# Edge convolution kernel: order and lead of the sync engine's per-half loads of attribute rows, node windows and edge rows in the near path

A Trainium2 kernel in raw Bass, reviewed for correctness before it was run.

## The reference

~~~python
import numpy as np
import jax
import jax.numpy as jnp
def _softmax(x, axis=-1):
    return jax.nn.softmax(x, axis=axis)
def _gelu(x):
    return jax.nn.gelu(x, approximate=True)
def _silu(x):
    return jax.nn.silu(x)
def _sigmoid(x):
    return jax.nn.sigmoid(x)
def _layernorm(x, axis=-1, eps=1e-05):
    m = jnp.mean(x, axis=axis, keepdims=True)
    v = jnp.var(x, axis=axis, keepdims=True)
    return (x - m) / jnp.sqrt(v + eps)
def _scatter_add(tgt, idx, src, axis=0):
    return tgt.at[idx].add(src)
def _segment_sum(src, seg, n):
    return jax.ops.segment_sum(src, seg, n)
kernel_name = 'mk_gnn_preln_d1_gnn_r8_bc4d4a'
def setup_inputs(seed: int=0):
    np.random.seed(seed)
    _w = jnp.asarray
    def _rec_inputs():
        import jax
        import jax.numpy as jnp
        _gk = jax.random.key(seed)
        x = -0.0009044 + 1 * jax.random.normal(jax.random.fold_in(_gk, 1), (12500, 32), jnp.float32)
        src = jax.random.randint(jax.random.fold_in(_gk, 2), (400000,), 0, 12500, jnp.int32)
        dst = jnp.minimum((12500 * jax.random.uniform(jax.random.fold_in(_gk, 3), (400000,)) ** 2.0).astype(jnp.int32), 99999)
        _o = jnp.argsort(dst, stable=True)
        src = src[_o]
        dst = dst[_o]
        edge_attr_2 = -5.09086e-05 + 0.577461 * jax.random.normal(jax.random.fold_in(_gk, 11), (400000, 2), jnp.float32)
        return (x, src, dst, edge_attr_2)
    x, src, dst, edge_attr_2 = _rec_inputs()
    def _L0_gnn_setup():
        import jax, jax.numpy as jnp
        import numpy as np
        N_NODES = 6250
        N_EDGES = 200000
        F_IN = 32
        F_OUT = 32
        BASIS = (4, 4)
        def _tent_basis(u, n):
            centers = jnp.linspace(-1.0, 1.0, n, dtype=u.dtype)
            h = 2.0 / (n - 1)
            return jnp.maximum(0.0, 1.0 - jnp.abs(u[:, None] - centers[None, :]) / h)
        key = jax.random.key(seed)
        k1, k2, k3, k4, k5 = jax.random.split(key, 5)
        x = jax.random.normal(k1, (N_NODES, F_IN), dtype=jnp.float32)
        edge_attr = jax.random.uniform(k2, (N_EDGES, 2), dtype=jnp.float32, minval=-1.0, maxval=1.0)
        weight = jax.random.uniform(k3, (*BASIS, F_IN, F_OUT), dtype=jnp.float32, minval=-0.05, maxval=0.05)
        src = jax.random.randint(k4, (N_EDGES,), 0, N_NODES)
        tgt = jax.random.randint(k5, (N_EDGES,), 0, N_NODES)
        edge_index = jnp.stack([tgt, src], axis=0).astype(jnp.int64)
        return {'x': x, 'edge_attr': edge_attr, 'weight': weight, 'edge_index': edge_index}
    _L0_gnn_all = _L0_gnn_setup()
    _L0_gnn_in = {k: v for k, v in _L0_gnn_all.items() if k in ('weight',)}
    del _L0_gnn_all
    return {'x': x, 'src': src, 'dst': dst, 'edge_attr_2': edge_attr_2, 'L0_gnn_weight': _L0_gnn_in['weight']}
def reference(x, src, dst, edge_attr_2, L0_gnn_weight):
    import jax
    import jax.numpy as jnp
    def _L0_gnn_ref(x, edge_attr, weight, edge_index):
        import jax, jax.numpy as jnp
        import numpy as np
        N_NODES = 6250
        N_EDGES = 200000
        F_IN = 32
        F_OUT = 32
        BASIS = (4, 4)
        def _tent_basis(u, n):
            centers = jnp.linspace(-1.0, 1.0, n, dtype=u.dtype)
            h = 2.0 / (n - 1)
            return jnp.maximum(0.0, 1.0 - jnp.abs(u[:, None] - centers[None, :]) / h)
        k1, k2, f_in, f_out = weight.shape
        n_nodes = x.shape[0]
        bu = _tent_basis(edge_attr[:, 0], k1)
        bv = _tent_basis(edge_attr[:, 1], k2)
        basis = (bu[:, :, None] * bv[:, None, :]).reshape(-1, k1 * k2)
        xj = x[edge_index[1]]
        w2 = weight.reshape(k1 * k2, f_in, f_out)
        msg = basis[:, 0:1] * (xj @ w2[0])
        for k in range(1, k1 * k2):
            msg = msg + basis[:, k:k + 1] * (xj @ w2[k])
        out = jax.ops.segment_sum(msg, edge_index[0], num_segments=n_nodes)
        return out
    edge_index = jnp.stack([src, dst])
    h = jnp.maximum(_layernorm(x, axis=-1), 0.0)
    x = x + _L0_gnn_ref(h, edge_attr_2, L0_gnn_weight, edge_index)
    return x
_drawn_inputs = setup_inputs
def setup_inputs(seed=0):
    import zlib
    import numpy as np
    out = dict(_drawn_inputs(seed))
    spreads = {}
    factors = {}
    for name, (base, spread) in spreads.items():
        noise = np.random.default_rng([zlib.crc32(name.encode()), seed]).standard_normal(out[name].shape)
        drawn = base * np.exp(spread * noise) if base else spread * noise
        out[name] = jnp.asarray(drawn.astype(out[name].dtype))
    for name, factor in factors.items():
        out[name] = (out[name] * factor).astype(out[name].dtype)
    return out
~~~

## The kernel before

This version passed the check below.

~~~python
from contextlib import ExitStack
import numpy as np
import concourse.bass as bass
from concourse import mybir
F32 = mybir.dt.float32
BF16 = mybir.dt.bfloat16
I32 = mybir.dt.int32
U8 = mybir.dt.uint8
U16 = mybir.dt.uint16
ALU = mybir.AluOpType
ACT = mybir.ActivationFunctionType
AX = mybir.AxisListType
P = 128
EPS = 1e-5
def edge_conv_kernel(nc, x, src, dst, attr, weight, out):
    N, F = x.shape
    E = src.shape[0]
    KU, KV, _, FO = weight.shape
    IO = KU * FO
    YROW = KV * IO
    WIN = P // KV
    SLOPE = (KU - 1) / 2.0
    TILES = E // P
    HT = (3, 2)
    H0 = (0, 3)
    RT = sum(HT)
    ROUNDS = TILES // RT
    HALVES = 2 * ROUNDS
    RE = RT * P
    NP = 125
    EP = E // NP
    RP = EP // RE
    TP = EP // P
    NN = N // NP
    NACC = RT
    AROWS = -(-(N + P) // (4 * P)) * 4 * P
    AR = AROWS // P
    assert E == ROUNDS * RE and EP == RP * RE and N == NP * NN and NN % 4 == 0
    NBLK = NN // 4
    NPART = 3
    LAST = HALVES - 1
    ctx = ExitStack()
    with ctx:
        def sb(name, shape, dt=F32):
            return ctx.enter_context(nc.sbuf_tensor(name, shape, dt))
        def sem(name):
            return ctx.enter_context(nc.semaphore(name))
        def dram(name, shape, dt=F32):
            return nc.dram_tensor(name, shape, dt, kind="Internal").ap()
        y_d = dram("y_table", (N, YROW))
        vrow_d = dram("v_parts", (NPART, E), BF16)
        rs_d = dram("r_and_src", (ROUNDS, 3 * RE), U8)
        base_d = dram("window_base", (ROUNDS, 4), I32)
        acc_d = [dram(f"accumulator_{b}", (AROWS, FO)) for b in range(NACC)]
        tent_u = sb("tent_u", [P, TILES, KU])
        src_col = sb("src_col", [P, TILES])
        ident = sb("ident", [P, P])
        tri = sb("tri", [P, P])
        node_col = sb("node_col", [P, 1])
        cv_col = sb("cv_col", [P, 1])
        cu = sb("cu", [P, KU])
        dummy_col = sb("dummy_col", [P, 1])
        int_col = sb("int_col", [P, 2], I32)
        ones_bf = sb("ones_bf", [NPART, P], BF16)
        eps_col = sb("eps_col", [P, 1])
        ones_col = sb("ones_col", [P, 1])
        far_i = sb("far_i", [1, 1], I32)
        attr_n = sb("attr_n", [NP, EP, 2])
        src_m = sb("src_m", [P, EP], I32)
        dst_m = sb("dst_m", [P, EP], I32)
        src_n, dst_n = src_m[0:NP, :], dst_m[0:NP, :]
        src_f = sb("src_f", [NP, EP])
        r_n = sb("r_n", [NP, EP], BF16)
        rs_n = sb("rs_n", [NP, RP, 3 * RE], U8)
        parts_m = sb("parts_m", [P, 2 * EP], BF16)
        parts = parts_m[0:NP, 0:2 * NPART * RE].rearrange("p (s k e) -> p s k e", s=2, k=NPART)
        rest = sb("rest", [NP, 2, RE])
        base_i = sb("base_i", [NP, RP, 4], I32)
        base_f = sb("base_f", [NP, RP, 2])
        span = sb("span", [NP, 4])
        zero = sb("zero", [P, AR * FO // 4])
        w_sb = sb("w_sb", [P, KV, KU, FO])
        stat = sb("stat", [NP, 3, NN])
        YST = 2
        ZN = 2 * NN * F + YST * 4 * YROW
        zone = sb("zone", [P, ZN])
        x_n = zone[0:NP, 0:NN * F]
        sq_n = zone[0:NP, NN * F:2 * NN * F]
        h_t = zone[:, NN * F:NN * F + NBLK * NP].rearrange("p (b n) -> p b n", n=NP)
        y_st = zone[:, 2 * NN * F:].rearrange("p (s g c) -> p s g c", s=YST, g=4)
        CMAX = HT[0] * P
        used = [0]
        def carve(cols):
            a = zone[:, used[0]:used[0] + cols]
            used[0] += cols
            assert used[0] <= ZN
            return a
        rs = [carve(3 * RE // 4).bitcast(U8) for _ in range(2)]
        pick = [carve(CMAX) for _ in range(4)]
        same = [carve(CMAX) for _ in range(4)]
        prod = [carve(CMAX) for _ in range(2)]
        msg = [carve(HT[0] * FO) for _ in range(4)]
        summed = [carve(FO) for _ in range(2 * RT)]
        count = [carve(HT[0]) for _ in range(4)]
        moved = [carve(HT[0]) for _ in range(4)]
        row_idx = carve(2 * RT).bitcast(I32)
        shared = used[0]
        vrow = [carve(CMAX // 2).bitcast(BF16)[0:NPART, :] for _ in range(4)]
        win = [carve(IO) for _ in range(4)]
        dist = [carve(CMAX) for _ in range(2)]
        tent_v = [carve(CMAX) for _ in range(4)]
        used[0] = shared
        yg = [carve(HT[0] * YROW) for _ in range(2)]
        tent_g = [carve(HT[0] * KV) for _ in range(2)]
        minus_g = [carve(HT[0] * KV) for _ in range(2)]
        dst_idx = carve(4 * HT[0]).bitcast(I32)
        v_col = parts_m[:, :].bitcast(F32)[:, 0:TILES]
        dst_f = src_m[0:NP, :].bitcast(F32)
        dst_col = dst_m[:, 0:TILES].bitcast(F32)
        bank = [ctx.enter_context(nc.psum_tensor(f"bank{i}", [P, 512], F32)) for i in range(8)]
        def r_row(slot):
            a = slot % 2
            return rs[slot // 2][:, H0[a] * P:(H0[a] + HT[a]) * P]
        def src_row(slot, t):
            start = (H0[slot % 2] + t) * P
            return rs[slot // 2][:, RE:3 * RE].bitcast(U16)[:, start:start + P]
        ps_v = [bank[a][:, 0:HT[a] * P] for a in range(2)]
        ps_g = [bank[2 + a][:, 0:HT[a] * P] for a in range(2)]
        ps_m = [bank[4 + a][:, 0:HT[a] * FO] for a in range(2)]
        ld_x, ld_w, ld_src, ld_dst, ld_attr = (sem(f"ld_{n}") for n in ("x", "w", "src", "dst", "attr"))
        const_step, const_ready = sem("const_step"), sem("const_ready")
        ln_step, ln_done = sem("ln_step"), sem("ln_done")
        zero_ready = sem("zero_ready")
        src_cast = sem("src_cast")
        part_step, part_done = sem("part_step"), sem("part_done")
        part_out = [sem(f"part_out{i}") for i in range(2)]
        r_step, r_done, rs_cast, rs_out = sem("r_step"), sem("r_done"), sem("rs_cast"), sem("rs_out")
        base_done, base_out = sem("base_done"), sem("base_out")
        far_ps, far_ready = sem("far_ps"), sem("far_ready")
        col_ps, col_read = sem("col_ps"), sem("col_read")
        abs_u, tent_u_done = sem("abs_u"), sem("tent_u_done")
        ht_ps, ht_read = sem("ht_ps"), sem("ht_read")
        y_ps, y_copy_a, y_copy_v = sem("y_ps"), sem("y_copy_a"), sem("y_copy_v")
        y_out = [sem(f"y_out{i}") for i in range(YST)]
        s_vrow = [sem(f"v_rows_in{i}") for i in range(4)]
        s_rs = [sem(f"r_src_in{i}") for i in range(2)]
        s_win = [sem(f"window_in{i}") for i in range(4)]
        s_gat = [sem(f"gathered{i}") for i in range(2)]
        v_ps = sem("v_broadcast")
        g_ps, m_ps = sem("gather_product"), sem("message_sums")
        dist_done, tv_done = sem("dist_done"), sem("tent_v_done")
        pick_done, same_done = sem("pick_done"), sem("same_done")
        prod_done, msg_done = sem("prod_done"), sem("msg_done")
        moved_done, idx_done = sem("moved_done"), sem("idx_done")
        sum_out = sem("sum_copied")
        landed = [sem(f"landed{b}") for b in range(NACC)]
        col2_ps, col2_free, col2_read, dst_cast = (sem(n) for n in ("col2_ps", "col2_free", "col2_read", "dst_cast"))
        tg_step, yg_mult, yg_done = sem("tg_step"), sem("yg_mult"), sem("yg_done")
        didx_done = sem("didx_done")
        scatter_turn, gather_turn, rs_turn = sem("scatter_turn"), sem("gather_turn"), sem("rs_turn")
        fin_in = [sem(f"fin_in{b}") for b in range(NACC)]
        fin_add, fin_out = sem("fin_add"), sem("fin_out")
        START = [32] + [16] * (NACC - 1)
        half_cols = [slice(H0[a] * P, (H0[a] + HT[a]) * P) for a in range(2)]
        def run_steps(eng, step, lead, lag):
            head = 6
            first = head // 2
            end = ROUNDS - 2 - (ROUNDS - 2 - first) % 2
            for h in range(-lead, head):
                step(h, h % 4, h // 2)
            with eng.Fori(first, end - 1, 2) as i:
                q = eng.snap(i)
                for k in range(4):
                    step(2 * q + k, (2 * first + k) % 4, q + k // 2)
            for h in range(2 * end, LAST + lag + 1):
                step(h, h % 4, h // 2)
        def inside(h, d):
            return not isinstance(h, int) or 0 <= h + d <= LAST
        def wait_half(eng, s, h, per=1):
            if not isinstance(h, int) or h >= 0:
                eng.wait_ge(s, h * per + per)
        def wait_slot(eng, s, h, slot, ring):
            if isinstance(h, int):
                eng.wait_ge(s, 16 * (h // ring + 1))
            else:
                eng.wait_ge(s, h * (16 // ring) + (16 - (slot % ring) * (16 // ring)))
        def wait_rs(eng, q, slot):
            eng.wait_ge(s_rs[slot // 2], 16 * (q // 2 + 1) if isinstance(q, int) else q * 8 + (16 - 8 * (slot // 2)))
        def tiles_of(q, a):
            return q * RT + H0[a]
        def cut(ap, start, n):
            return ap[:, start:start + n] if isinstance(start, int) else ap[:, bass.ds(start, n)]
        def fin_buf(b):
            if b < 3:
                part = NN * F // KU
                return tent_u[0:NP, b * part:(b + 1) * part, :].rearrange("p t i -> p (t i)")
            part = NN * F // 2
            return attr_n[:, (b - 3) * part:(b - 2) * part, :].rearrange("p e c -> p (e c)")
        block = ctx.enter_context(nc.Block())
        @block.sync
        def _(sp):
            sp.dma_start(x_n, x.rearrange("(p n) f -> p (n f)", p=NP)).then_inc(ld_x, 16)
            sp.dma_start(src_n[:, :], src.rearrange("(p e) -> p e", p=NP)).then_inc(ld_src, 16)
            sp.dma_start(attr_n[:, :, :], attr.rearrange("(p e) c -> p e c", p=NP)).then_inc(ld_attr, 16)
            for g in range(4):
                for i in range(KU):
                    sp.dma_start(w_sb[g * F:(g + 1) * F, :, i, :],
                                 weight[i].rearrange("j f o -> f j o")).then_inc(ld_w, 16)
            sp.dma_start(dst_n[:, :], dst.rearrange("(p e) -> p e", p=NP)).then_inc(ld_dst, 16)
            sp.wait_ge(base_done, 1)
            sp.dma_start(base_d.rearrange("(p r) c -> p r c", p=NP), base_i[:, :, :]).then_inc(base_out, 16)
            sp.wait_ge(rs_cast, 2)
            sp.dma_start(rs_d.rearrange("(p r) c -> p r c", p=NP), rs_n[:, :, :]).then_inc(rs_out, 16)
            vrow_v = vrow_d.rearrange("k (p c e) -> p k c e", p=NP, c=RP)
            y_v = y_d.rearrange("(p n) c -> p n c", p=NP)
            def store_parts(c):
                sp.wait_ge(part_done, c + 1)
                sp.dma_start(vrow_v[:, :, c, :], parts[:, c % 2, :, :]).then_inc(part_out[c % 2], 16)
            def store_y(b):
                sp.wait_ge(y_copy_a, 2 * (b + 1))
                sp.wait_ge(y_copy_v, 2 * (b + 1))
                sp.dma_start(y_v[:, 4 * b:4 * b + 4, :], y_st[0:NP, b % YST, :, :]).then_inc(y_out[b % YST], 16)
            for b in range(NBLK):
                if b % 3 == 0 and b // 3 < RP:
                    store_parts(b // 3)
                store_y(b)
            sp.wait_ge(base_out, 16)
            sp.wait_ge(rs_out, 16)
            for i in range(2):
                sp.wait_ge(part_out[i], 16 * len(range(i, RP, 2)))
            for i in range(YST):
                sp.wait_ge(y_out[i], 16 * len(range(i, NBLK, YST)))
            sp.wait_ge(far_ready, 1)
            y_w = y_d.rearrange("n (j c) -> (n j) c", j=KV)
            def load_rs(h, slot, q):
                line = rs_d[q:q + 1, :] if isinstance(q, int) else rs_d[bass.ds(q, 1), :]
                wait_half(sp, same_done, h - 3)
                sp.sem_inc(rs_turn, 1)
                sp.dma_start(rs[slot // 2], line.to_broadcast([P, 3 * RE])).then_inc(s_rs[slot // 2], 16)
            def windows_step(base):
                def step(h, slot, q):
                    a = slot % 2
                    if a == 0:
                        lines = [base_d[q:q + 1, i:i + 1] if isinstance(q, int) else base_d[bass.ds(q, 1), i:i + 1]
                                 for i in range(2)]
                        base[:] = [sp.value_load(line, min_val=0, max_val=N - WIN) for line in lines]
                    wait_half(sp, v_ps, h - 4)
                    start = tiles_of(q, a) * P
                    sp.dma_start(vrow[slot][:, 0:HT[a] * P], cut(vrow_d, start, HT[a] * P)).then_inc(s_vrow[slot], 16)
                    wait_half(sp, g_ps, h - 4)
                    sp.dma_start(win[slot], y_w[bass.ds(base[a] * KV, P), :]).then_inc(s_win[slot], 16)
                    if a == 1:
                        load_rs(h - 1, slot, q)
                return step
            def far_step(h, slot, q):
                if slot % 2 == 0:
                    load_rs(h, slot, q)
            far = sp.value_load(far_i[0:1, 0:1], min_val=0, max_val=1)
            with sp.If(far == 0):
                run_steps(sp, windows_step([None, None]), 0, 0)
            with sp.Else():
                run_steps(sp, far_step, 0, 0)
            for b in range(NACC):
                sp.wait_ge(landed[b], START[b] + 16 * ROUNDS)
                dest = fin_buf(b)
                sp.dma_start(dest, acc_d[b][0:N, :].rearrange("(p n) f -> p (n f)", p=NP)).then_inc(fin_in[b], 16)
            sp.wait_ge(fin_add, NACC - 1)
            sp.dma_start(out.rearrange("(p n) f -> p (n f)", p=NP), fin_buf(0)).then_inc(fin_out, 16)
            sp.wait_ge(fin_out, 16)
        @block.gpsimd
        def _(pool):
            steps = [0]
            def chain(ins):
                ins.then_inc(const_step, 1)
                steps[0] += 1
                pool.wait_ge(const_step, steps[0])
            nc.gpsimd.memset(zero[:, :], 0.0).then_inc(zero_ready, 1)
            chain(nc.gpsimd.memset(ident[:, :], 0.0))
            chain(nc.gpsimd.affine_select(out=ident[:, :], in_=ident[:, :], compare_op=ALU.not_equal, fill=1.0,
                                          base=0, pattern=[[-1, P]], channel_multiplier=1))
            chain(nc.gpsimd.memset(tri[:, :], 1.0))
            chain(nc.gpsimd.affine_select(out=tri[:, :], in_=tri[:, :], compare_op=ALU.is_ge, fill=0.0,
                                          base=0, pattern=[[-1, P]], channel_multiplier=1))
            chain(nc.gpsimd.memset(ones_bf[:, :], 1.0))
            chain(nc.gpsimd.iota(int_col[:, 0:1], pattern=[[0, 1]], base=0, channel_multiplier=1))
            nc.gpsimd.tensor_scalar(dummy_col[:, :], int_col[:, 0:1], float(N), None, ALU.add).then_inc(const_ready, 1)
            pool.dma_start(acc_d[0][0:N, :].rearrange("(p n) f -> p (n f)", p=NP),
                         x.rearrange("(p n) f -> p (n f)", p=NP)).then_inc(landed[0], 16)
            pool.wait_ge(zero_ready, 1)
            rest_rows = AROWS - N
            zp = max(d for d in range(1, P + 1) if rest_rows % d == 0)
            pool.dma_start(acc_d[0][N:AROWS, :].rearrange("(p n) f -> p (n f)", p=zp),
                         zero[0:zp, 0:rest_rows // zp * FO]).then_inc(landed[0], 16)
            zsrc = zero[:, :].unsqueeze(1).to_broadcast([P, 4, AR * FO // 4])
            for b in range(1, NACC):
                pool.dma_start(acc_d[b].rearrange("(p k n) f -> p k (n f)", p=P, k=4), zsrc)\
                  .then_inc(landed[b], 16)
            pool.wait_ge(r_done, 1)
            nc.gpsimd.tensor_copy(rs_n[:, :, 0:RE], r_n[:, :].rearrange("p (r e) -> p r e", r=RP)).then_inc(rs_cast, 1)
            pool.wait_ge(ld_attr, 16)
            n = [0]
            def link(ins):
                ins.then_inc(part_step, 1)
                n[0] += 1
                pool.wait_ge(part_step, n[0])
            for c in range(RP):
                s = c % 2
                if c >= 2:
                    pool.wait_ge(part_out[s], 16 * (c // 2))
                e = slice(c * RE, (c + 1) * RE)
                v = attr_n[:, e, 1]
                link(nc.gpsimd.tensor_copy(parts[:, s, 0, :], v))
                link(nc.gpsimd.tensor_tensor(rest[:, 0, :], v, parts[:, s, 0, :], ALU.subtract))
                link(nc.gpsimd.tensor_copy(parts[:, s, 1, :], rest[:, 0, :]))
                nc.gpsimd.tensor_tensor(parts[:, s, 2, :], rest[:, 0, :], parts[:, s, 1, :], ALU.subtract)\
                  .then_inc(part_done, 1)
                pool.wait_ge(part_done, c + 1)
            for i in range(YST):
                pool.wait_ge(y_out[i], 16 * len(range(i, NBLK, YST)))
            pool.wait_ge(far_ready, 1)
            def scatter(h, slot, q):
                a = slot % 2
                wait_half(pool, sum_out, h)
                wait_half(pool, idx_done, h)
                for b in range(H0[a], H0[a] + HT[a]):
                    pool.wait_ge(landed[b], q * 16 + START[b])
                pool.sem_inc(scatter_turn, 1)
                for t in range(HT[a]):
                    b = H0[a] + t
                    k = (slot // 2) * RT + b
                    idx = row_idx[:, k:k + 1]
                    pool.indirect_dma_start(acc_d[b], bass.IndirectOffsetOnAxis(ap=idx, axis=0),
                                            summed[k], None,
                                            compute_op=ALU.add).then_inc(landed[b], 16)
            def gather_scatter(h, slot, q):
                if inside(h, 2):
                    a = slot % 2
                    slot2 = (slot + 2) % 4
                    wait_half(pool, yg_done, h)
                    wait_half(pool, didx_done, h + 2)
                    pool.sem_inc(gather_turn, 1)
                    for t in range(HT[a]):
                        k = slot2 * HT[0] + t
                        idx = dst_idx[:, k:k + 1]
                        pool.indirect_dma_start(yg[a][:, t * YROW:(t + 1) * YROW], None, y_d,
                                                bass.IndirectOffsetOnAxis(ap=idx, axis=0)).then_inc(s_gat[a], 16)
                if inside(h, 0):
                    scatter(h, slot, q)
            far = pool.value_load(far_i[0:1, 0:1], min_val=0, max_val=1)
            with pool.If(far == 0):
                run_steps(pool, scatter, 0, 0)
            with pool.Else():
                run_steps(pool, gather_scatter, 2, 0)
        NCB = -(-TP // 4)
        def columns(c):
            m = min(4, TP - 4 * c)
            return m
        @block.scalar
        def _(act):
            act.wait_ge(ld_src, 16)
            nc.scalar.copy(src_f[:, :], src_n[:, :]).then_inc(src_cast, 1)
            nc.scalar.copy(rs_n[:, :, RE:3 * RE].bitcast(U16), src_n[:, :].rearrange("p (r e) -> p r e", r=RP))\
              .then_inc(rs_cast, 1)
            act.wait_ge(const_ready, 2)
            for c in range(NCB):
                m = columns(c)
                act.wait_ge(col_ps, 2 * c + 1)
                dest = src_col[:, :].rearrange("p (a k) -> p k a", k=TP)[:, 4 * c:4 * c + m, :]
                nc.scalar.copy(dest, bank[6][:, 0:m * NP].rearrange("p (k a) -> p k a", k=m)).then_inc(col_read, 1)
                act.wait_ge(col_ps, 2 * c + 2)
                for i in range(KU):
                    dest = tent_u[:, :, i].rearrange("p (a k) -> p k a", k=TP)[:, 4 * c:4 * c + m, :]
                    last = nc.scalar.activation(dest, bank[7][:, 0:m * NP].rearrange("p (k a) -> p k a", k=m),
                                                ACT.Abs, bias=cu[:, i:i + 1], scale=1.0)
                last.then_inc(col_read, 1)
            act.wait_ge(col_read, 2 * NCB)
            flat = tent_u[:, :, :].rearrange("p t i -> p (t i)")
            nc.scalar.activation(flat, flat, ACT.Relu, bias=ones_col[:, :], scale=-SLOPE).then_inc(tent_u_done, 1)
            act.wait_ge(ln_step, 3)
            nc.scalar.activation(sq_n, x_n, ACT.Square).then_inc(ln_step, 1)
            act.wait_ge(ln_step, 5)
            nc.scalar.activation(stat[:, 1, :], stat[:, 2, :], ACT.Sqrt, bias=eps_col[0:NP, :], scale=1.0 / F)\
              .then_inc(ln_step, 1)
            for b in range(NBLK):
                if b >= YST:
                    act.wait_ge(y_out[b % YST], 16 * (b // YST))
                for g in (1, 3):
                    act.wait_ge(y_ps, 4 * b + g + 1)
                    nc.scalar.copy(y_st[0:NP, b % YST, g, :], bank[2 + g][0:NP, :]).then_inc(y_copy_a, 1)
            for i in range(YST):
                act.wait_ge(y_out[i], 16 * len(range(i, NBLK, YST)))
            act.wait_ge(far_ready, 1)
            def tents(h, slot):
                a = slot % 2
                cols = HT[a] * P
                wait_half(act, v_ps, h)
                wait_half(act, tv_done, h - 2)
                nc.scalar.activation(dist[a][:, 0:cols], ps_v[a], ACT.Abs, bias=cv_col[:, :], scale=1.0)\
                  .then_inc(dist_done, 1)
                wait_half(act, pick_done, h - 4)
                wait_half(act, dist_done, h)
                nc.scalar.activation(tent_v[slot][:, 0:cols], dist[a][:, 0:cols], ACT.Relu,
                                     bias=ones_col[:, :], scale=-SLOPE).then_inc(tv_done, 1)
            def copy_sums(h, slot, q):
                a = slot % 2
                wait_half(act, m_ps, h)
                if not isinstance(h, int) or h >= 4:
                    for b in range(H0[a], H0[a] + HT[a]):
                        act.wait_ge(landed[b], q * 16 + START[b] - 16)
                for t in range(HT[a]):
                    ins = nc.scalar.copy(summed[(slot // 2) * RT + H0[a] + t], ps_m[a][:, t * FO:(t + 1) * FO])
                ins.then_inc(sum_out, 1)
            def step(h, slot, q, windows=True):
                if inside(h, -4):
                    copy_sums(h - 4, slot, q - 2)
                if windows and inside(h, 2):
                    tents(h + 2, (slot + 2) % 4)
            far = act.value_load(far_i[0:1, 0:1], min_val=0, max_val=1)
            with act.If(far == 0):
                run_steps(act, step, 2, 4)
            with act.Else():
                run_steps(act, lambda h, slot, q: step(h, slot, q, False), 0, 4)
        @block.vector
        def _(dve):
            nc.vector.memset(ones_col[:, :], 1.0)
            nc.vector.memset(eps_col[:, :], EPS)
            for i in range(KU):
                last = nc.vector.memset(cu[:, i:i + 1], 1.0 - 2.0 * i / (KU - 1))
            last.then_inc(const_ready, 1)
            dve.wait_ge(ld_x, 16)
            x3 = x_n.rearrange("p (n f) -> p n f", f=F)
            sq3 = sq_n.rearrange("p (n f) -> p n f", f=F)
            wide = [NP, NN, F]
            nc.vector.tensor_reduce(stat[:, 0, :], x3, AX.X, ALU.add).then_inc(ln_step, 1)
            dve.wait_ge(ln_step, 1)
            nc.vector.tensor_scalar(stat[:, 1, :], stat[:, 0, :], 1.0 / F, None, ALU.mult).then_inc(ln_step, 1)
            dve.wait_ge(ln_step, 2)
            nc.vector.tensor_tensor(x3, x3, stat[:, 1, :].unsqueeze(2).to_broadcast(wide), ALU.subtract)\
              .then_inc(ln_step, 1)
            dve.wait_ge(ln_step, 4)
            nc.vector.tensor_reduce(stat[:, 2, :], sq3, AX.X, ALU.add).then_inc(ln_step, 1)
            dve.wait_ge(ln_step, 6)
            nc.vector.reciprocal(stat[:, 0, :], stat[:, 1, :]).then_inc(ln_step, 1)
            dve.wait_ge(ln_step, 7)
            nc.vector.scalar_tensor_tensor(out=x3, in0=x3, scalar=0.0,
                                           in1=stat[:, 0, :].unsqueeze(2).to_broadcast(wide),
                                           op0=ALU.max, op1=ALU.mult).then_inc(ln_done, 1)
            dve.wait_ge(const_ready, 2)
            nc.vector.tensor_scalar(int_col[:, 1:2], int_col[:, 0:1], 2, None, ALU.arith_shift_right)\
              .then_inc(r_step, 1)
            dve.wait_ge(r_step, 1)
            nc.vector.tensor_copy(node_col[:, :], int_col[:, 1:2]).then_inc(r_step, 1)
            dve.wait_ge(r_step, 2)
            nc.vector.tensor_scalar(int_col[:, 1:2], int_col[:, 0:1], KV - 1, None, ALU.bitwise_and)\
              .then_inc(r_step, 1)
            dve.wait_ge(r_step, 3)
            nc.vector.tensor_scalar(cv_col[:, :], int_col[:, 1:2], -2.0 / (KV - 1), 1.0, ALU.mult, ALU.add)\
              .then_inc(r_step, 1)
            dve.wait_ge(ld_dst, 16)
            d5 = dst_n[:, :].rearrange("p (r t e) -> p r t e", r=RP, t=RT)
            nc.vector.memset(base_i[:, :, :], 0).then_inc(r_step, 1)
            dve.wait_ge(r_step, 5)
            for a in range(2):
                nc.vector.tensor_scalar(base_f[:, :, a], d5[:, :, H0[a], 0], float(N - WIN), None, ALU.min)
                last = nc.vector.tensor_scalar(base_i[:, :, a], d5[:, :, H0[a], 0], float(N - WIN), None, ALU.min)
            last.then_inc(base_done, 1)
            dve.wait_ge(base_done, 1)
            dr = dst_n[:, :].rearrange("p (r c) -> p r c", r=RP)
            rr = r_n[:, :].rearrange("p (r c) -> p r c", r=RP)
            for a in range(2):
                last = nc.vector.tensor_tensor(rr[:, :, half_cols[a]], dr[:, :, half_cols[a]],
                                               base_f[:, :, a:a + 1].to_broadcast([NP, RP, HT[a] * P]), ALU.subtract)
            last.then_inc(r_done, 1)
            dve.wait_ge(r_done, 1)
            nc.vector.tensor_reduce(span[:, 0:1], r_n[:, :], AX.X, ALU.min)
            nc.vector.tensor_reduce(span[:, 1:2], r_n[:, :], AX.X, ALU.max).then_inc(r_step, 1)
            dve.wait_ge(r_step, 6)
            nc.vector.tensor_scalar(span[:, 0:1], span[:, 0:1], 0.0, None, ALU.is_lt)
            nc.vector.tensor_scalar(span[:, 1:2], span[:, 1:2], float(WIN - 1), None, ALU.is_gt).then_inc(r_step, 1)
            dve.wait_ge(r_step, 7)
            nc.vector.tensor_tensor(span[:, 2:3], span[:, 0:1], span[:, 1:2], ALU.add).then_inc(r_step, 1)
            for b in range(NBLK + 1):
                if b < NBLK:
                    dve.wait_ge(ht_ps, b + 1)
                    nc.vector.tensor_copy(h_t[:, b, :], bank[b % 2][:, 0:NP]).then_inc(ht_read, 1)
                if b >= 1:
                    c = b - 1
                    if c >= YST:
                        dve.wait_ge(y_out[c % YST], 16 * (c // YST))
                    for g in (0, 2):
                        dve.wait_ge(y_ps, 4 * c + g + 1)
                        nc.vector.tensor_copy(y_st[0:NP, c % YST, g, :], bank[2 + g][0:NP, :]).then_inc(y_copy_v, 1)
            dve.wait_ge(far_ps, 1)
            nc.vector.tensor_scalar(far_i[0:1, 0:1], bank[0][0:1, 0:1], 1.0, None, ALU.min).then_inc(far_ready, 1)
            dve.wait_ge(far_ready, 1)
            for i in range(YST):
                dve.wait_ge(y_out[i], 16 * len(range(i, NBLK, YST)))
            dve.wait_ge(tent_u_done, 1)
            dve.wait_ge(part_done, RP)
            def build_pick(h, slot, q):
                a = slot % 2
                cols = HT[a] * P
                wait_rs(dve, q, slot)
                wait_half(dve, tv_done, h)
                wait_half(dve, g_ps, h - 4)
                nc.vector.scalar_tensor_tensor(out=pick[slot][:, 0:cols], in0=r_row(slot), scalar=node_col[:, :],
                                               in1=tent_v[slot][:, 0:cols], op0=ALU.is_equal, op1=ALU.mult)\
                  .then_inc(pick_done, 1)
            def build_same(h, slot, q):
                a = slot % 2
                wait_rs(dve, q, slot)
                wait_half(dve, m_ps, h - 4)
                wait_half(dve, moved_done, h - 4)
                for t in range(HT[a]):
                    ins = nc.vector.scalar_tensor_tensor(
                        out=same[slot][:, t * P:(t + 1) * P], in0=src_row(slot, t),
                        scalar=cut(src_col, tiles_of(q, a) + t, 1), in1=tri[:, :],
                        op0=ALU.is_equal, op1=ALU.mult, accum_out=count[slot][:, t:t + 1])
                ins.then_inc(same_done, 1)
            def weigh(h, slot, q):
                a = slot % 2
                n = HT[a]
                if far_form[0]:
                    g_in = pick[slot][:, 0:n * P]
                    wait_half(dve, yg_done, h)
                else:
                    g_in = ps_g[a]
                    wait_half(dve, g_ps, h)
                wait_half(dve, msg_done, h - 2)
                tu = cut(tent_u, tiles_of(q, a), n).rearrange("p t i -> p (t i)")
                nc.vector.tensor_tensor(prod[a][:, 0:n * IO].rearrange("p (k o) -> p k o", o=FO),
                                        g_in.rearrange("p (k o) -> p k o", o=FO),
                                        tu.unsqueeze(2).to_broadcast([P, n * KU, FO]), ALU.mult).then_inc(prod_done, 1)
            def sum_i(h, slot):
                a = slot % 2
                n = HT[a]
                wait_half(dve, prod_done, h)
                wait_half(dve, m_ps, h - 4)
                nc.vector.tensor_reduce(msg[slot][:, 0:n * FO].rearrange("p (t o) -> p t o", o=FO),
                                        prod[a][:, 0:n * IO].rearrange("p (t i o) -> p t o i", t=n, i=KU),
                                        AX.X, ALU.add).then_inc(msg_done, 1)
            def mark_repeats(h, slot):
                a = slot % 2
                n = HT[a]
                wait_half(dve, same_done, h)
                wait_half(dve, idx_done, h - 4)
                nc.vector.scalar_tensor_tensor(out=moved[slot][:, 0:n], in0=count[slot][:, 0:n], scalar=1.0,
                                               in1=dummy_col[:, :].to_broadcast([P, n]),
                                               op0=ALU.is_gt, op1=ALU.mult).then_inc(moved_done, 1)
            def choose_rows(h, slot, q):
                a = slot % 2
                n = HT[a]
                wait_half(dve, moved_done, h)
                t0 = tiles_of(q, a)
                if not isinstance(h, int) or h >= 4:
                    for b in range(H0[a], H0[a] + n):
                        dve.wait_ge(landed[b], q * 16 + START[b] - 16)
                k = (slot // 2) * RT + H0[a]
                nc.vector.tensor_tensor(row_idx[:, k:k + n], moved[slot][:, 0:n], cut(src_col, t0, n), ALU.max)\
                  .then_inc(idx_done, 1)
            far_form = [False]
            def combine(h, slot, q):
                a = slot % 2
                n = HT[a]
                tg = tent_g[a][:, 0:n * KV].rearrange("p (t j) -> p t j", j=KV)
                wait_half(dve, yg_done, h - 2)
                nc.vector.tensor_tensor(tg, cut(v_col, tiles_of(q, a), n).unsqueeze(2).to_broadcast([P, n, KV]),
                                        cu[:, :].unsqueeze(1).to_broadcast([P, n, KV]), ALU.add).then_inc(tg_step, 1)
                dve.wait_ge(tg_step, h * 4 + 1)
                flat = tent_g[a][:, 0:n * KV]
                nc.vector.tensor_scalar(minus_g[a][:, 0:n * KV], flat, -1.0, None, ALU.mult).then_inc(tg_step, 1)
                dve.wait_ge(tg_step, h * 4 + 2)
                nc.vector.tensor_tensor(flat, flat, minus_g[a][:, 0:n * KV], ALU.max).then_inc(tg_step, 1)
                dve.wait_ge(tg_step, h * 4 + 3)
                nc.vector.tensor_scalar(flat, flat, -SLOPE, 1.0, ALU.mult, ALU.add).then_inc(tg_step, 1)
                dve.wait_ge(tg_step, h * 4 + 4)
                dve.wait_ge(s_gat[a], q * (16 * n) + 16 * n)
                y4 = yg[a][:, 0:n * YROW].rearrange("p (k c) -> p k c", c=IO)
                nc.vector.scalar_tensor_tensor(out=y4, in0=flat.unsqueeze(2).to_broadcast([P, n * KV, IO]), scalar=0.0,
                                               in1=y4, op0=ALU.max, op1=ALU.mult).then_inc(yg_mult, 1)
                wait_half(dve, yg_mult, h)
                for t in range(n):
                    ins = nc.vector.tensor_reduce(pick[slot][:, t * P:(t + 1) * P],
                                                  yg[a][:, t * YROW:(t + 1) * YROW].rearrange("p (j c) -> p c j", j=KV),
                                                  AX.X, ALU.add)
                ins.then_inc(yg_done, 1)
            def index_dst(h, slot, q):
                a = slot % 2
                wait_half(dve, yg_mult, h - 4)
                nc.vector.tensor_copy(dst_idx[:, slot * HT[0]:slot * HT[0] + HT[a]],
                                      cut(dst_col, tiles_of(q, a), HT[a])).then_inc(didx_done, 1)
            def step(h, slot, q):
                if inside(h, -2):
                    weigh(h - 2, (slot - 2) % 4, q - 1)
                if inside(h, 0):
                    if far_form[0]:
                        combine(h, slot, q)
                    else:
                        build_pick(h, slot, q)
                if inside(h, -2):
                    sum_i(h - 2, (slot - 2) % 4)
                if far_form[0] and inside(h, 4):
                    index_dst(h + 4, slot, q + 2)
                if inside(h, -3):
                    mark_repeats(h - 3, (slot - 3) % 4)
                if inside(h, 0):
                    build_same(h, slot, q)
                if inside(h, -3):
                    choose_rows(h - 3, (slot - 3) % 4, q - 2 + slot % 2)
            far = dve.value_load(far_i[0:1, 0:1], min_val=0, max_val=1)
            with dve.If(far == 0):
                run_steps(dve, step, 0, 3)
            with dve.Else():
                far_form[0] = True
                nc.vector.tensor_copy(dst_f, dst_n[:, :]).then_inc(dst_cast, 1)
                for c in range(NCB):
                    m = columns(c)
                    dve.wait_ge(col2_ps, c + 1)
                    for k, dest in enumerate((dst_col, v_col)):
                        last = nc.vector.tensor_copy(
                            dest.rearrange("p (a k) -> p k a", k=TP)[:, 4 * c:4 * c + m, :],
                            bank[6 + k][:, 0:m * NP].rearrange("p (k a) -> p k a", k=m))
                    if c < NCB - 1:
                        last.then_inc(col2_free, 1)
                    else:
                        last.then_inc(col2_read, 1)
                dve.wait_ge(col2_read, 1)
                run_steps(dve, step, 4, 3)
            dve.wait_ge(fin_in[0], 16)
            for b in range(1, NACC):
                dve.wait_ge(fin_in[b], 16)
                if b >= 2:
                    dve.wait_ge(fin_add, b - 1)
                nc.vector.tensor_tensor(fin_buf(0), fin_buf(0), fin_buf(b), ALU.add).then_inc(fin_add, 1)
        @block.tensor
        def _(pe):
            idn = ident[0:NP, 0:NP]
            pe.wait_ge(const_ready, 2)
            pe.wait_ge(src_cast, 1)
            pe.wait_ge(ld_attr, 16)
            for c in range(NCB):
                m = columns(c)
                for k in range(2):
                    if c >= 1:
                        pe.wait_ge(col_read, 2 * c - 1 + k)
                    for t in range(m):
                        e = slice((4 * c + t) * P, (4 * c + t + 1) * P)
                        ins = nc.tensor.transpose(bank[6 + k][:, t * NP:(t + 1) * NP],
                                                  src_f[:, e] if k == 0 else attr_n[:, e, 0], idn)
                    ins.then_inc(col_ps, 1)
            pe.wait_ge(ln_done, 1)
            pe.wait_ge(ld_w, 16 * 4 * KU)
            def turn(b):
                if b >= 2:
                    pe.wait_ge(ht_read, b - 1)
                nc.tensor.transpose(bank[b % 2][:, 0:NP], x_n[:, b * P:(b + 1) * P], idn).then_inc(ht_ps, 1)
            turn(0)
            for b in range(NBLK):
                if b + 1 < NBLK:
                    turn(b + 1)
                pe.wait_ge(ht_read, b + 1)
                for g in range(4):
                    if b >= 1:
                        pe.wait_ge((y_copy_v, y_copy_a)[g % 2], 2 * (b - 1) + g // 2 + 1)
                    nc.tensor.matmul(bank[2 + g][0:NP, :], h_t[g * F:(g + 1) * F, b, :],
                                     w_sb[g * F:(g + 1) * F, :, :, :].rearrange("p j i o -> p (j i o)"),
                                     start=True, stop=True, tile_position=(g * F, 0)).then_inc(y_ps, 1)
            pe.wait_ge(r_step, 8)
            pe.wait_ge(ht_read, NBLK)
            nc.tensor.matmul(bank[0][0:1, 0:1], span[:, 2:3], ones_col[0:NP, :], start=True, stop=True)\
              .then_inc(far_ps, 1)
            pe.wait_ge(far_ready, 1)
            pe.wait_ge(y_copy_a, 2 * NBLK)
            pe.wait_ge(y_copy_v, 2 * NBLK)
            pe.wait_ge(col_read, 2 * NCB)
            def broadcast_v(h, slot):
                a = slot % 2
                wait_slot(pe, s_vrow[slot], h, slot, 4)
                wait_half(pe, dist_done, h - 2)
                nc.tensor.matmul(ps_v[a], ones_bf[:, :], vrow[slot][:, 0:HT[a] * P], start=True, stop=True)\
                  .then_inc(v_ps, 1)
            def gather(h, slot):
                a = slot % 2
                wait_half(pe, pick_done, h)
                wait_slot(pe, s_win[slot], h, slot, 4)
                wait_half(pe, prod_done, h - 2)
                for t in range(HT[a]):
                    ins = nc.tensor.matmul(ps_g[a][:, t * P:(t + 1) * P], pick[slot][:, t * P:(t + 1) * P],
                                           win[slot], start=True, stop=True)
                ins.then_inc(g_ps, 1)
            def sum_same(h, slot):
                a = slot % 2
                wait_half(pe, same_done, h)
                wait_half(pe, msg_done, h)
                wait_half(pe, sum_out, h - 2)
                for t in range(HT[a]):
                    ins = nc.tensor.matmul(ps_m[a][:, t * FO:(t + 1) * FO], same[slot][:, t * P:(t + 1) * P],
                                           msg[slot][:, t * FO:(t + 1) * FO], start=True, stop=True)
                ins.then_inc(m_ps, 1)
            def step(h, slot, q, windows=True):
                if windows and inside(h, 2):
                    broadcast_v(h + 2, (slot + 2) % 4)
                if windows and inside(h, 0):
                    gather(h, slot)
                if inside(h, -3):
                    sum_same(h - 3, (slot - 3) % 4)
            far = pe.value_load(far_i[0:1, 0:1], min_val=0, max_val=1)
            with pe.If(far == 0):
                run_steps(pe, step, 2, 3)
            with pe.Else():
                pe.wait_ge(dst_cast, 1)
                for c in range(NCB):
                    m = columns(c)
                    if c >= 1:
                        pe.wait_ge(col2_free, c)
                    for k in range(2):
                        for t in range(m):
                            e = slice((4 * c + t) * P, (4 * c + t + 1) * P)
                            ins = nc.tensor.transpose(bank[6 + k][:, t * NP:(t + 1) * NP],
                                                      dst_f[:, e] if k == 0 else attr_n[:, e, 1], idn)
                    ins.then_inc(col2_ps, 1)
                pe.wait_ge(col2_read, 1)
                run_steps(pe, lambda h, slot, q: step(h, slot, q, False), 1, 3)
_INS = ["x", "src", "dst", "edge_attr_2", "L0_gnn_weight"]
def kernel(**inputs):
    import concourse.bacc as _bacc
    from concourse.bass_utils import run_bass_kernel_spmd as _run
    nc = _bacc.Bacc("TRN2", target_bir_lowering=False, num_devices=1)
    arrays, args = {}, []
    for name in _INS:
        a = np.ascontiguousarray(inputs[name])
        arrays[f"in_{name}"] = a
        args.append(nc.dram_tensor(f"in_{name}", a.shape, mybir.dt.from_np(a.dtype), kind="ExternalInput").ap())
    shape = inputs["x"].shape
    args.append(nc.dram_tensor("out_x", shape, F32, kind="ExternalOutput").ap())
    edge_conv_kernel(nc, *args)
    r = _run(nc, [arrays], core_ids=[0])
    return r.results[0]["out_x"]
~~~

## The change

The tensor engine broadcasts the attribute row of half h+2 during its step h, so that row is wanted two halves before the node window of the same number. The change moves the `vrow` load into its own function `load_v` and runs it two halves ahead of the window load, ahead of the `value_load` of the window bases. `run_steps` gets a lead of 2 on the sync engine to fill the first two slots. Ring sizes, semaphores and all consumers stay the same.

~~~diff
--- before.py
+++ after.py
@@ -236,18 +236,24 @@
                 line = rs_d[q:q + 1, :] if isinstance(q, int) else rs_d[bass.ds(q, 1), :]
                 wait_half(sp, same_done, h - 3)
                 sp.sem_inc(rs_turn, 1)
                 sp.dma_start(rs[slot // 2], line.to_broadcast([P, 3 * RE])).then_inc(s_rs[slot // 2], 16)
-            def windows_step(base):
+            def load_v(h, slot, q):
+                start = tiles_of(q, slot % 2) * P
+                cols = HT[slot % 2] * P
+                wait_half(sp, v_ps, h - 4)
+                sp.dma_start(vrow[slot][:, 0:cols], cut(vrow_d, start, cols)).then_inc(s_vrow[slot], 16)
+            def window_step(base):
                 def step(h, slot, q):
+                    if inside(h, 2):
+                        load_v(h + 2, (slot + 2) % 4, q + 1)
+                    if not inside(h, 0):
+                        return
                     a = slot % 2
                     if a == 0:
                         lines = [base_d[q:q + 1, i:i + 1] if isinstance(q, int) else base_d[bass.ds(q, 1), i:i + 1]
                                  for i in range(2)]
                         base[:] = [sp.value_load(line, min_val=0, max_val=N - WIN) for line in lines]
-                    wait_half(sp, v_ps, h - 4)
-                    start = tiles_of(q, a) * P
-                    sp.dma_start(vrow[slot][:, 0:HT[a] * P], cut(vrow_d, start, HT[a] * P)).then_inc(s_vrow[slot], 16)
                     wait_half(sp, g_ps, h - 4)
                     sp.dma_start(win[slot], y_w[bass.ds(base[a] * KV, P), :]).then_inc(s_win[slot], 16)
                     if a == 1:
                         load_rs(h - 1, slot, q)
@@ -256,9 +262,9 @@
                 if slot % 2 == 0:
                     load_rs(h, slot, q)
             far = sp.value_load(far_i[0:1, 0:1], min_val=0, max_val=1)
             with sp.If(far == 0):
-                run_steps(sp, windows_step([None, None]), 0, 0)
+                run_steps(sp, window_step([None, None]), 2, 0)
             with sp.Else():
                 run_steps(sp, far_step, 0, 0)
             for b in range(NACC):
                 sp.wait_ge(landed[b], START[b] + 16 * ROUNDS)
~~~

## The check

The check is the build for the chip, then a run in the instruction-level simulator with its race detector on. The run must end, and the outputs must be finite and agree with the reference within bounds. The ways it can end:

A. it passes
B. a data race: two accesses to the same memory (SBUF, PSUM or DRAM) that nothing orders, a PSUM bank conflict among them
C. a semaphore race: a wait that different increments can meet, or an increment or clear that is not ordered with a wait and can change what the wait sees
D. deadlock or hang: instructions wait on each other for ever, whether the build finds the cycle, the simulator stops, or the run times out
E. NaN or inf turns up in an output or on the way
F. wrong values: finite, but they differ from the reference by more than the check allows
G. a read of memory that was never written or still holds another tile's data, or an access out of bounds
H. the build refuses the kernel: no space, an operand or instruction that the hardware rules do not allow, or a check of the builder such as low-precision accumulation
I. the chip stops the program with an error

## The review, before the run

**Sizes.** E = 400000 gives 3125 tiles, ROUNDS = 625, HALVES = 1250 and LAST = 1249. In `run_steps`, `first` = 3 and `end` = 623. The head therefore runs h = -2..5, the loop runs q = 3, 5, ..., 621 (h = 6..1245), and the tail runs h = 1246..1249.

**Trip count of `load_v`.**
- The head loads halves 0..7. At h = -2, slot 2 and q = -1 give `load_v(0, 0, 0)`; at h = -1, slot 3 gives `load_v(1, 1, 0)`.
- The loop loads 8..1247.
- The tail loads 1248 and 1249, then `inside(h, 2)` stops it.
- That is 1250 loads, one per `broadcast_v`. The shifted arguments agree: (h+2)//2 = q+1, (h+2)%4 = (slot+2)%4, and the parity is unchanged.
- `if not inside(h, 0): return` skips the window and rs loads for the two lead steps, so `base` is first set at h = 0. The loop begins at slot 2 and the tail at slot 2, both with a == 0, so `base` is always fresh.

**`vrow[slot]` reuse.** The DMA writes it and `broadcast_v` reads it. For half n, `wait_half(sp, v_ps, h - 4)` waits for v_ps >= n-3, so broadcasts 0..n-4 are complete. Half n-4 was the previous user of that slot. Halves 0..3 need no wait, because each slot is fresh.

**`s_vrow[slot]` counts.** The tensor engine waits for 16*(n//4+1). The DMA for n starts only after broadcast n-4, which itself waited for the previous 16. Two DMAs never share one semaphore in flight. The completion rule in the Trainium skill (DMA: Bandwidth & Descriptors), that only the full 16 proves the data landed, is respected.

**Deadlock.** This is the place that deserves the least trust, since the sync engine now blocks on a later broadcast. At sync step h the new wait needs broadcast h-2, which the tensor engine issues at the start of its step h-4. The wait `wait_half(sp, g_ps, h - 4)` in the same sync step already needs gather h-4, which comes later in that tensor step. The new wait is implied by one that existed.

Reaching tensor step h-4 needs windows up to h-5 and the rs line for half h-5. That rs line is issued no later than sync step h-4. ScalarE needs `tents(h-4)`, and behind it `copy_sums(h-10)`, both of lower index. There is no cycle.

**Overlay in `zone`.** `shared` = 5538, so `vrow` covers columns 5538..6306, over the tail of `h_t` (3200..6325). `h_t` was last read by the matmuls that raise `y_ps`. Those precede the copies, `store_y` and `y_out`. The sync engine waits for all of `y_out` and for `far_ready` before the branch, so the two earlier DMAs stay behind those waits. `sq_n` and `x_n` were finished earlier still.

**Source `vrow_d`.** All `part_out` waits come before the branch.

**Bounds.** In the loop the largest round is 621+1+1 = 623. Its last column is (623*5+3)*128 + 256 = 399360, below 400000. The tail reaches round 624, which ends exactly at 400000.

**`win`, `rs`, `ps_v`.**
- The window wait is unchanged.
- `load_rs(h - 1, slot, q)` still waits for both halves of round q-2 through `same_done`; `build_pick` precedes `build_same` on VectorE.
- An earlier row cannot overwrite `ps_v`, because `broadcast_v` still waits on `dist_done` of h-2.

**Far branch.** `far_step` keeps lead 0 and loads no rows. The data should take the near branch: about 16 edges per node at the sparse end means 384 edges span about 24 nodes of 32.

**Build.** The renamed function is used at its only call. Shapes remain [3, 384] or [3, 256] bf16. The loop holds as many DMAs and base loads as before, with only constants in the expressions changed.

**Numerics.** The values and the order of arithmetic are untouched.

Chances: A 95%, B 1.5%, C 1%, D 1%, E 0.2%, F 0.5%, G 0.3%, H 0.4%, I 0.1%.
Forecast: A.

## The result

The version passed the check.

## Which parts matter

Each of these was run through the same check:

- the change without its part at lines 247 to 249 (from `wait_half(sp, v_ps, h - 4)`) of the kernel before: failed with a data race ("RaceCondition: Single-core race (core 0) / WRITE(zone) without proper synchronization with prior op READ(zone) which is PE instruction #177, but this WRITE is only synchronized with PE instructions through #176. The current op is SDMA packets on HWDGE queue of SP (qSPDynamicHW) engines 0,1,2 (#55 on engine 0). / Prior Instruction I-3570 :  PE Matmult wait:S[v_rows_in0]>=16 out=[dt.float32@bank0_set:[[512, 128], [1, 384]]] in=[dt.bfloat16@zone_set+11076:[[20992, 3], [1, 384]], dt.bfloat16@ones_bf_set:[[128, 3], [1, 128]]] start_tensor_calc=True stop_tenso")

## Why

The change moves one DMA two halves earlier. It holds because every half still has exactly one row load, and from half 4 on that load waits for the last reader of its slot.

**One load per half.** With `run_steps(sp, window_step([None, None]), 2, 0)`, the head runs h = -2..5 and loads halves 0..7. The loop runs h = 6..1245 and loads 8..1247. The tail runs h = 1246..1249 and loads 1248 and 1249, after which `inside(h, 2)` is false. That is 1250 loads for 1250 broadcasts. The return on `if not inside(h, 0):` keeps the two lead steps from issuing windows or reading bases.

**The run with a part left out.** In that run the three old lines stayed in the window step while `load_v` was also present, so the program holds two loads of each row.
- The reported read waits on `S[v_rows_in0]>=16` and takes three partitions of 384 columns. In the code that is `broadcast_v` for half 0, from slot 0.
- Its address `zone_set+11076`, in bf16 elements, is fp32 column 5538, the `shared` offset where `vrow[0]` begins.
- The write is on the SP queue, engines 0, 1 and 2. That fits a three-row load, not a 128-partition window or rs load.
- At h = 0 the retained `wait_half(sp, v_ps, h - 4)` issues no wait, because -4 is negative. The second load of half 0 is therefore ordered against nothing the tensor engine does with the first. `load_v` for half 4, the next proper user of that slot, waits for `v_ps >= 1`, the increment of that very matmul.

So adding the early load is correct only together with removing the late one. The duplicate would also have raised each `s_vrow` by 32 per half, against waits that count 16. The run stopped at the race, so that second effect is not shown.

**Slot reuse.** For half n, `load_v` waits for `v_ps >= n - 3`, which means broadcasts 0..n-4. Half n-4 is the previous user of `vrow[n % 4]`. The same wait keeps one DMA in flight per `s_vrow` semaphore, so 16*(n//4+1) cannot be met early. Passing `h` instead of `h + 2` to `load_v`, with the shifted slot and `q`, would load the same rows, since `start` comes from `q` and `slot`. Its wait would then cover only broadcasts 0..h-4, while the slot's last reader is broadcast h-2 (not run).

**No cycle.** In sync step h the code order is the `v_ps` wait for broadcast h-2, then the base loads, then the `g_ps` wait for gather h-4. The tensor engine issues broadcast h-2 at the start of its step h-4, and gather h-4 later in the same step. From h = 4 on, the earlier wait is therefore implied by one the step already had. At h = 2 and 3 the `g_ps` wait is skipped and the `v_ps` wait stands alone; it asks for broadcasts 0 and 1, whose rows the two lead steps load without a wait. To reach that broadcast, the tensor engine needs the row of half h-2, from sync step h-4, and the windows up to h-5. It also needs picks up to h-5, whose rs line is issued by sync step h-4. All of these precede sync step h.

A lead of 0 would have hung (not run). The tensor engine's first instruction in the branch waits for `s_vrow[0] >= 16`. On sync, the first load into slot 0 would be half 4, in step 2, behind `v_ps >= 1`. That increment comes only after the waiting broadcast.

**Start of the overlay.** `vrow` lies over the tail of `h_t`. The waits on `y_out`, `part_out` and `far_ready` come before the branch in sync order, so the two lead loads stay behind them.

**Not settled.** The left-out run tests only the pairing of addition and removal. The choice of lead, each single wait and the far branch were not tried separately. Nothing shown tells whether the earlier load saves time.

## On a chip

The pass does not show the gain in time or whether the results hold on hardware; no chip run is shown. The row load spans three partitions. By the Trainium skill (DMA: Bandwidth & Descriptors), a hardware-generated DMA on few engines has most of its semaphore increment written at once, so safety on a chip rests on the code's waits for full multiples of 16 with one such DMA in flight per semaphore.

## The review in hindsight

The forecast was right. Two steps decided it: the count "1250 loads, one per `broadcast_v`", and the remark that the new wait "is implied by one that existed". The first is the property the left-out run breaks: with two loads per half, the load of half 0 inside the step has no wait at all. The review also placed `vrow` at column 5538, which the tool message's address confirms. It put the data on the near branch by estimate, and the matmul in that message shows that branch was taken.

One small flaw: the remark that the new wait is implied holds from h = 4 on. At h = 2 and 3 the `g_ps` wait is skipped, so the `v_ps` wait is a new one there; it can be met because the lead steps load the rows of broadcasts 0 and 1.

## What to carry to other kernels

When a load is moved earlier in a pipelined loop, count the loads per slot over head, loop and tail, and check that the old issue is gone. A duplicate in the first trips may have no wait at all, because the ring's reuse wait is skipped for the first users of each slot. Then compare the moved wait with the waits already in the same step: check whether one of those implies it in every trip, the first trips included, and whether anything issued between the two is needed to meet it. Where a wait must tell one DMA's landing from the next one's, keep one DMA in flight per semaphore and wait for full multiples of 16, as the Trainium skill advises.
